# A change to a kernel

A Trainium2 kernel in raw Bass. Each change is traced through the code before it is run; then its result is given, and at the end why.

## The inputs

From the reference program:

~~~python
kernel_name = 'mk_vit_tower_cls_d2_tok_img1024_r4_51289d'
~~~

The reference program's inputs, by name, type and shape:

~~~text
x: float32 [4, 1, 512, 256]
cls_tok: float32 [1, 1, 256]
L0_tok_w_qkv: float32 [768, 256]
L0_tok_b_qkv: float32 [768]
L0_tok_w_out: float32 [256, 256]
L0_tok_b_out: float32 [256]
L0_attn_wq_w: float32 [256, 256]
L0_attn_wq_b: float32 [256]
L0_attn_wk_w: float32 [256, 256]
L0_attn_wk_b: float32 [256]
L0_attn_wv_w: float32 [256, 256]
L0_attn_wv_b: float32 [256]
L0_attn_wo_w: float32 [256, 256]
L0_attn_wo_b: float32 [256]
L0_ffn_moe_router: float32 [256, 8]
L0_ffn_moe_w13: float32 [8, 256, 1024]
L0_ffn_moe_w2: float32 [8, 512, 256]
L1_attn_Wq: float32 [256, 256]
L1_attn_bq: float32 [256]
L1_attn_Wk: float32 [256, 256]
L1_attn_bk: float32 [256]
L1_attn_Wv: float32 [256, 256]
L1_attn_bv: float32 [256]
L1_attn_Wo: float32 [256, 256]
L1_attn_bo: float32 [256]
L1_ffn_gate_wi: float32 [256, 1024]
L1_ffn_gate_bi: float32 [1024]
L1_ffn_gate_wo: float32 [1024, 256]
L1_ffn_gate_bo: float32 [256]
L1_ffn_exp_wi: float32 [8, 256, 1024]
L1_ffn_exp_bi: float32 [8, 1024]
L1_ffn_exp_wo: float32 [8, 1024, 256]
L1_ffn_exp_bo: float32 [8, 256]
~~~

## The kernel

This version passes the check below. Parts that the changes do not touch are left out, as marked.

~~~python
from contextlib import ExitStack, contextmanager
from itertools import groupby
import numpy as np
import concourse.bass as bass
from concourse import mybir
F32 = mybir.dt.float32
BF16 = mybir.dt.bfloat16
U32 = mybir.dt.uint32
I32 = mybir.dt.int32
ALU = mybir.AluOpType
ACT = mybir.ActivationFunctionType
AX_X = mybir.AxisListType.X
P = 128
B = 4
S = 512
D = 256
DC = D // P
NH = 16
HD = D // NH
NQ = S // P
NT = B * NQ
G = 4
HG = NH // G
STRIP = 32
SPLIT = 3
Q_ORDER = (2, 1, 0, 0, 0, 1)
K_ORDER = (0, 0, 0, 1, 2, 1)
PARTS = len(Q_ORDER)
NLOADS = len(list(groupby(Q_ORDER))) + len(list(groupby(K_ORDER))) + 1
E = 8
EPS = 1e-5
MASKED = -1e30
TAKEN = -3e38
K_TOP = 32
# ... lines 35 to 45 left out
EARLY = 3
FINISH_AFTER = 4
class Chip:
# ... lines 49 to 61 left out
        for dst, src in pairs:
            eng.dma_start(dst, src).then_inc(self.fetched, 16)
        self.fetches += len(pairs)
    def sbuf(self, stack, name, shape, dt):
        return stack.enter_context(self.nc.sbuf_tensor(name, shape, dt))
    def psum(self, stack, name, shape, dt=F32):
        return stack.enter_context(self.nc.psum_tensor(name, shape, dt))
    def sem(self, stack, name):
        sem = self.nc.alloc_semaphore(name)
        if stack is not self.stack:
            self.stage_sems.append(sem)
        return sem
def constants(c):
    nc = c.nc
    c.ident = c.sbuf(c.stack, "ident", [P, P], F32)
    c.ident_bf = c.sbuf(c.stack, "ident_bf", [P, P], BF16)
    c.mask_qk = c.sbuf(c.stack, "mask_qk", [P, P], BF16)
    c.mask_kq = c.sbuf(c.stack, "mask_kq", [P, P], BF16)
    c.pick_cls = c.sbuf(c.stack, "pick_cls", [B, B, P], F32)
    c.before = c.sbuf(c.stack, "before", [P, P], BF16)
# ... lines 82 to 88 left out
    with c.stage() as st:
        filled = c.sem(st, "const_filled")
        with nc.Block() as block:
            @block.gpsimd
            def _(pool):
# ... lines 94 to 104 left out
                pool.affine_select(out=c.mask_kq[:, :], in_=c.mask_kq[:, :], compare_op=ALU.is_ge, fill=MASKED,
                                   base=0, pattern=[[1, P]], channel_multiplier=-1).then_inc(filled, 1)
# ... lines 107 to 111 left out
                pool.memset(c.before[:, :], 1.0).then_inc(filled, 1)
# ... lines 113 to 118 left out
                pool.iota(c.steps[:, :], pattern=[[P, NT + 1]], base=0, channel_multiplier=0,
                          allow_small_or_imprecise_dtypes=True).then_inc(filled, 1)
                pool.wait_ge(filled, 17)
                pool.affine_select(out=c.before[:, :], in_=c.before[:, :], compare_op=ALU.is_gt, fill=0.0,
                                   base=0, pattern=[[1, P]], channel_multiplier=-1).then_inc(filled, 1)
                pool.affine_select(out=c.valid[:, NT:NT + 1], in_=c.valid[:, NT:NT + 1], compare_op=ALU.is_ge,
                                   fill=0.0, base=B - 1, pattern=[[0, 1]], channel_multiplier=-1).then_inc(filled, 1)
                pool.wait_ge(filled, 19)
def load_step(sp, c, b, g, q, k, v, loaded):
    heads = slice(g * HG, g * HG + HG)
    for dst, parts, order in ((q, c.qd[b], Q_ORDER), (k, c.kd[k.shape[2]][b], K_ORDER)):
        at = 0
        for part, run in groupby(order):
            n = len(list(run))
            src = parts[part:part + 1, :, heads, :]
            if n > 1:
                src = src.broadcast_to([n, HD, HG, dst.shape[2]])
# ... lines 136 to 145 stand in the diff
        hi = c.sbuf(st, f"{tag}_hi", [P, 4, S + 1], BF16)
        mid = c.sbuf(st, f"{tag}_mid", [P, 4, S + 1], BF16)
# ... lines 148 to 153 stand in the diff
            plain = c.sbuf(st, f"{tag}_plain", [P, 2, S], F32)
        ps = c.psum(st, f"{tag}_ps", [P, 2, S])
        ps_rot = c.psum(st, f"{tag}_ps_rot", [P, 2, S])
        ps_v = c.psum(st, f"{tag}_ps_v", [P, 2, S])
        ps_c = c.psum(st, f"{tag}_ps_c", [P, 2, S])
# ... lines 159 to 165 left out
        rest_ok = c.sem(st, f"{tag}_rest_ok")
        mid_ok = c.sem(st, f"{tag}_mid_ok")
        lo_ok = c.sem(st, f"{tag}_lo_ok")
        stored = [c.sem(st, f"{tag}_stored{i}") for i in range(4)]
# ... lines 170 to 175 stand in the diff
        block = st.enter_context(nc.Block())
        def span(k):
            return slice(0 if cls and k // 2 == 1 else 1, S + 1)
        @block.sync
        def _(sp):
            for i in range(4):
                sp.sem_inc(stored[i], 16)
            for b in range(B):
                for k in range(4):
                    which, gg = k // 2, k % 2
                    dst = (c.qd, c.kd[S + 1 if cls else S])[which]
                    for part, (tile, ok, free) in enumerate(((hi, hi_ok, 0), (mid, mid_ok, 0), (lo, lo_ok, 2))):
                        sp.wait_ge(ok, b * 4 + (k + 1 + free))
# ... lines 189 to 198 stand in the diff
        def _(pe):
            pe.wait_ge(c.fetched, fetched)
            if cls:
# ... lines 202 to 209 left out
            for b in range(B):
                for k in range(4):
                    which, gg = k // 2, k % 2
                    pe.wait_ge(full_ok, b * 4 + (k + 1))
                    for ch in range(DC):
                        mm = pe.matmul(ps[:, k % 2, :], w[:, ch, which * D + gg * P:which * D + gg * P + P],
                                       c.xt[:, ch, b, 1:S + 1], start=ch == 0, stop=ch == DC - 1)
                    if rope:
                        at = (3 + which) * D + gg * P
# ... lines 219 to 228 left out
        def _(dve):
# ... lines 230 to 235 left out
            if cls:
                dve.wait_ge(cls_mm, 1)
                for gg in range(DC):
                    dve.tensor_scalar(kcls[:, gg, :], ps_c[:, 0, gg * B:gg * B + B], qkb[:, gg, 1:2], None,
# ... lines 240 to 245 stand in the diff
                dve.wait_ge(tables, 2)
            per_image = 4 * turns + (2 if cls else 0)
            def split(b, k):
# ... lines 249 to 251 left out
                dve.tensor_tensor(rest[:, k % 2, span(k)], full[:, k % 2, span(k)], hi[:, k, span(k)],
                                  ALU.subtract).then_inc(rest_ok, 1)
                n = b * NQ + k
                dve.wait_ge(v_mm, n + 1)
                dve.tensor_tensor(va[:, bass.ds(n, 1), :, 0:HD].rearrange("p a h d -> p (a h) d"),
                                  ps_v[:, k % 2, 0:D].rearrange("p (h d) -> p h d", d=HD),
                                  vb[:, :].rearrange("p (h d) -> p h d", d=HD), ALU.add).then_inc(v_ok, 1)
            def image(b, before):
                done = 0
                for k in range(4):
# ... lines 262 to 265 left out
                    if cls and which == 1:
                        dve.tensor_copy(full[:, k % 2, 0:1], kcls[:, gg, bass.ds(b, 1)]).then_inc(turn_ok, 1)
                        done += 1
                    if rope:
                        dve.scalar_tensor_tensor(out=plain[:, k % 2, :], in0=ps[:, k % 2, :],
                                                 scalar=qkb[:, gg, which:which + 1], in1=cos[:, which, :],
                                                 op0=ALU.add, op1=ALU.mult).then_inc(turn_ok, 1)
# ... lines 273 to 293 left out
        def _(act):
            def second_part(b, k):
                act.wait_ge(rest_ok, b * 4 + (k + 3))
                act.activation(mid[:, k, span(k)], rest[:, k % 2, span(k)], ACT.Copy).then_inc(mid_ok, 1)
            def image(b, before):
                for k in range(4):
                    act.wait_ge(full_ok, b * 4 + (k + 3))
                    act.wait_ge(stored[k], b * step_stores + 16)
                    act.activation(hi[:, k, span(k)], full[:, k % 2, span(k)], ACT.Copy).then_inc(hi_ok, 1)
                    if k:
                        second_part(b, k - 1)
                    elif before:
                        second_part(b - 1, 3)
            image(0, False)
            with act.Fori(1, B) as b:
                image(b, True)
            second_part(B - 1, 3)
        @block.gpsimd
        def _(pool):
# ... lines 313 to 318 stand in the diff
                    pool.tensor_tensor(lo[:, k, span(k)], rest[:, k % 2, span(k)], mid[:, k, span(k)],
                                       ALU.subtract).then_inc(lo_ok, 1)
def attend(c, tag, causal, clear=False, fetch=()):
    nc = c.nc
    k0 = 1 if causal else 0
    units = NQ * HG
    plan = FIRST_PASS[causal]
    with c.stage() as st:
        qs = [c.sbuf(st, f"{tag}_qs{i}", [P, HG, S], BF16) for i in range(G)]
        ks = [c.sbuf(st, f"{tag}_ks{i}", [P, HG, S + k0], BF16) for i in range(G)]
        vs = [c.sbuf(st, f"{tag}_vs{i}", [P, NQ, P], F32) for i in range(G)]
        et = c.sbuf(st, f"{tag}_et", [P, 2, HG, S], F32)
        pv_rows = c.sbuf(st, f"{tag}_pv_rows", [P, S], F32)
        rowmax = c.sbuf(st, f"{tag}_rowmax", [P, 2, units], F32)
        top = c.sbuf(st, f"{tag}_top", [P, units], F32)
        cls_raw = c.sbuf(st, f"{tag}_cls_raw", [P, units], F32)
# ... lines 335 to 337 left out
        p_cls = c.sbuf(st, f"{tag}_p_cls", [P, 2, units], F32)
        v_cls = c.sbuf(st, f"{tag}_v_cls", [P, B, D], F32)
        cls_part = c.sbuf(st, f"{tag}_cls_part", [P, NQ, HG, HD], F32)
        raw = c.sbuf(st, f"{tag}_raw", [P, NQ, HG, HD], F32)
        den = c.sbuf(st, f"{tag}_den", [P, units], F32)
        rden = c.sbuf(st, f"{tag}_rden", [P, units], F32)
        ps_st = c.psum(st, f"{tag}_ps_st", [P, HG, S])
        ps_s = c.psum(st, f"{tag}_ps_s", [P, 2, S])
        ps_pv = c.psum(st, f"{tag}_ps_pv", [P, S])
# ... lines 347 to 349 left out
        loaded = [c.sem(st, f"{tag}_loaded{i}") for i in range(G)]
        ready = c.sem(st, f"{tag}_ready")
        vcls_mm = c.sem(st, f"{tag}_vcls_mm")
        cls_row = c.sem(st, f"{tag}_cls_row")
        s_mm = c.sem(st, f"{tag}_s_mm")
        max_ok = c.sem(st, f"{tag}_max_ok")
        neg_chain = c.sem(st, f"{tag}_neg_chain")
        fin_chain = c.sem(st, f"{tag}_fin_chain")
        vcls_ok = c.sem(st, f"{tag}_vcls_ok")
        neg_ok = c.sem(st, f"{tag}_neg_ok")
# ... lines 360 to 366 left out
        pv_mm = c.sem(st, f"{tag}_pv_mm")
        pv_out = c.sem(st, f"{tag}_pv_out")
        bt_mm = c.sem(st, f"{tag}_bt_mm")
        fin_ok = c.sem(st, f"{tag}_fin_ok")
        block = st.enter_context(nc.Block())
        def keys(qt):
            return (qt + 1) * P if causal else S
        def q_from(kt):
            return kt * P if causal else 0
        def over_steps(eng, step):
            step(0, 0, False, True, True)
            with eng.Fori(0, B - 1) as b:
                for g in range(1, G + 1):
                    step(b, g, True, True, True)
            for g in range(1, G):
                step(B - 1, g, True, g + 1 < G, g + 2 < G)
# ... lines 383 to 442 left out
            def values(b, g, kt):
                pe.wait_ge(exp_ok, b * (G * 8) + (g * 8 + 2 * kt + 4))
                if kt == 0:
                    pe.wait_ge(fin_ok, b * G + (g + 1))
                for h in range(HG):
                    mm = pe.matmul(ps_pv[h * STRIP:h * STRIP + STRIP, q_from(kt):],
                                   vs[g % G][:, kt, h * STRIP:h * STRIP + STRIP],
                                   et[:, kt % 2, h, q_from(kt):], start=kt == 0, stop=kt == NQ - 1)
                mm.then_inc(pv_mm, 1)
# ... lines 452 to 458 left out
                def scores(n):
                    if more:
                        score_units(b, g + 1, range(ahead[0], ahead[0] + n))
                    ahead[0] += n
# ... lines 463 to 512 left out
            def step(b, g, before, more, more2):
                for kt in range(NQ):
                    act.wait_ge(pv_mm, b * (G * NQ) + (g * NQ + kt + 1))
                    for pr in range(2):
                        act.wait_ge(st_mm, b * (G * 8) + (g * 8 + 2 * kt + pr + 1))
                        act.activation(et[:, kt % 2, 2 * pr:2 * pr + 2, q_from(kt):],
                                       ps_st[:, 2 * pr:2 * pr + 2, q_from(kt):], ACT.Exp).then_inc(exp_ok, 1)
                act.wait_ge(pv_mm, b * (G * NQ) + (g * NQ + NQ + 2))
                act.activation(pv_rows[:, :], ps_pv[:, :], ACT.Copy).then_inc(pv_out, 1)
                if more:
                    neg_copy(b, g + 1)
                if more and causal:
                    cls_exp(b, g + 1)
# ... lines 526 to 533 left out
        def _(dve):
# ... lines 535 to 542 left out
            def negate(b, g):
                base = b * (G * n_neg) + g * n_neg
                dve.wait_ge(max_ok, b * (G * units) + (g * units + units + 2))
                src = rowmax[:, g % 2, :]
                if causal:
                    dve.wait_ge(cls_mm, b * G + (g + 1))
                    dve.tensor_copy(cls_raw[:, :], ps_cls[:, 0:units]).then_inc(neg_chain, 1)
                    dve.wait_ge(neg_chain, base + 1)
                    dve.tensor_tensor(top[:, :], src, cls_raw[:, :], ALU.max).then_inc(neg_chain, 1)
                    dve.wait_ge(neg_chain, base + 2)
                    src = top[:, :]
                dve.tensor_scalar(neg[:, :, 0], src, -1.0, None, ALU.mult).then_inc(neg_chain, 1)
                dve.wait_ge(neg_chain, base + (3 if causal else 1))
                dve.scalar_tensor_tensor(out=neg[:, :, 1], in0=src, scalar=-1.0, in1=neg[:, :, 0],
                                         op0=ALU.mult, op1=ALU.subtract).then_inc(neg_ok, 1)
                if causal:
                    dve.wait_ge(neg_ok, b * G + (g + 2))
                    dve.tensor_tensor(neg_sum[:, :], neg[:, :, 0], neg[:, :, 1], ALU.add).then_inc(neg_chain, 1)
                    dve.wait_ge(neg_chain, base + 4)
                    dve.wait_ge(pcls_ok, b * G + (g + 1))
                    dve.tensor_tensor(cls_score[:, :], cls_raw[:, :], neg_sum[:, :], ALU.add
                                      ).then_inc(sc_ok, 1)
# ... lines 565 to 599 left out
            def step(b, g, before, more, more2):
                if more:
                    maxima(b, g + 1, range(EARLY, EARLY + FINISH_AFTER))
                if before:
                    finish(b, g - 1)
                if more:
                    maxima(b, g + 1, range(EARLY + FINISH_AFTER, units))
                    negate(b, g + 1)
                if more2:
                    maxima(b, g + 2, range(EARLY - 1))
                if more:
                    neg_copy(b, g + 1)
                if more2:
                    maxima(b, g + 2, range(EARLY - 1, EARLY))
            dve.memset(neg[:, :, :], 0.0).then_inc(ready, 1)
            for i in range(2):
                dve.memset(ks[i][PARTS * HD:P, :, :], 1.0).then_inc(ready, 1)
            dve.wait_ge(ready, G + 1)
            dve.sem_inc(max_ok, 2)
            dve.sem_inc(pv_mm, 2)
            dve.sem_inc(fin_ok, 1)
            dve.sem_inc(neg_ok, 1)
            dve.sem_inc(pcls_ok, 1)
            if causal:
                dve.wait_ge(vcls_mm, 1)
                dve.tensor_copy(v_cls[:, :, :], ps_st[:, :, 0:D]).then_inc(vcls_ok, 1)
                dve.tensor_copy(c.ctx[0:B, NT, :], c.vcls[:, :]).then_inc(cls_row, 1)
            maxima(0, 0, range(units))
            negate(0, 0)
            maxima(0, 1, range(EARLY - 1))
            neg_copy(0, 0)
# ... lines 631 to 919 stand in the diff
    tiles = NT + (1 if cls else 0)
    with c.stage() as st:
        wo = c.sbuf(st, f"{tag}_wo", [P, DC, D], F32)
# ... lines 923 to 930 left out
        xn = keep if keep is not None else c.sbuf(st, f"{tag}_xn", [P, n_all, D], F32)
        ps_t = c.psum(st, f"{tag}_ps_t", [P, 2, S])
        ps_o = c.psum(st, f"{tag}_ps_o", [P, 2, S])
        ps_x = c.psum(st, f"{tag}_ps_x", [P, 2, S])
        w_in = c.sem(st, f"{tag}_wo_in")
        t_mm = c.sem(st, f"{tag}_t_mm")
        t_out = c.sem(st, f"{tag}_t_out")
# ... lines 938 to 958 left out
            def turn(n):
                r = rows(n)
                if n >= 2:
                    pe.wait_ge(t_out, n - 1)
                for ch in range(DC):
                    mm = pe.transpose(ps_t[:, n % 2, ch * P:ch * P + r], c.ctx[0:r, n, ch * P:ch * P + P],
                                      c.ident[0:r, 0:r])
                mm.then_inc(t_mm, 1)
# ... lines 967 to 1064 left out
        both = c.sbuf(st, f"{tag}_both", [P, n_all, E], BF16)
        base = c.sbuf(st, f"{tag}_base", [P, n_all + 1, E], F32)
        begin = c.sbuf(st, f"{tag}_begin", [P, E + 1], F32)
        tiles = c.sbuf(st, f"{tag}_tiles", [P, E], F32)
# ... lines 1069 to 1071 left out
        mine = c.sbuf(st, f"{tag}_mine", [P, 2, n_all, E], F32)
        at = c.sbuf(st, f"{tag}_at", [P, 2, n_all], F32)
# ... lines 1074 to 1155 left out
        rows = c.sbuf(st, f"{tag}_rows", [P, 2, D], F32)
# ... lines 1157 to 1346 left out
        rows = c.sbuf(st, f"{tag}_rows", [P, 2, D], F32)
# ... lines 1348 to 1839 left out
def norm(c, tag, fetch):
    nc = c.nc
    with c.stage() as st:
# ... lines 1843 to 1847 left out
        ps_t = c.psum(st, f"{tag}_ps_xt", [P, 2, S])
# ... lines 1849 to 1854 left out
        t_mm = c.sem(st, f"{tag}_xt_mm")
        t_out = c.sem(st, f"{tag}_xt_out")
# ... lines 1857 to 1876 left out
        def _(pe):
            for n in range(NT + 1):
# ... lines 1879 to 1885 left out
                mm.then_inc(t_mm, 1)
        @block.scalar
        def _(act):
            act.wait_ge(aggr_ok, NT + 1)
            act.wait_ge(eps_ok, 1)
            act.activation(rstd[:, :], mv[:, :, 1], ACT.Sqrt, bias=eps[:, 0:1]).then_inc(std_ok, 1)
            for n in range(NT + 1):
                act.wait_ge(t_mm, n + 1)
                src = ps_t[:, n % 2, 0:DC * P].rearrange("p (c t) -> p c t", c=DC)
                if n < NT:
                    at = 1 + (n % NQ) * P
                    act.activation(c.xt[:, :, n // NQ, at:at + P], src, ACT.Copy).then_inc(t_out, 1)
                else:
                    act.activation(c.xt[:, :, :, 0], src[:, :, 0:B], ACT.Copy).then_inc(t_out, 1)
# ... lines 1900 to 1905 left out
def program(nc, a, out):
    with ExitStack() as stack:
        c = Chip(nc, stack)
        c.qd = nc.dram_tensor("q_parts", [B, SPLIT, HD, NH, S], BF16, kind="Internal").ap()
# ... lines 1910 to 1915 stand in the diff
        c.h = c.sbuf(stack, "h", [P, NT + 1, D], F32)
        c.vcls = c.sbuf(stack, "vcls", [B, D], F32)
        c.row = c.sbuf(stack, "row", [P, 2, NT + 1], U32)
# ... lines 1919 to 1922 left out
        c.ctx = c.sbuf(stack, "ctx", [P, NT + 1, D], F32)
        with ExitStack() as wide:
# ... lines 1925 to 1929 left out
            load_patches(c, a["x_t"], a["cls"], get_tok)
            project(c, "tok", *w_tok, cls=False)
# ... lines 1932 to 1986 left out
    scale = np.float32(2500.0) ** (np.float32(2.0) * np.arange(half, dtype=np.float32) / np.float32(HD))
# ... lines 1988 to 2019 left out
~~~

## The check

Each version is built for the chip and then run in the instruction-level simulator with its race detector on. The run must end, and the outputs must be finite and agree with the reference within bounds. A version can fail by a data race, a semaphore race, a deadlock, NaN or inf, wrong values, a read of memory that it has not written, or a refusal by the build. The simulator fills memory that was never written with NaN and refuses most reads of bytes that still belong to an earlier tile.

## Change 1, to the kernel above

~~~diff
--- before.py
+++ after.py
@@ -136,10 +136,12 @@
             sp.dma_start(dst[at * HD:(at + n) * HD, :, :], src.rearrange("i d h t -> (i d) h t") if n == 1 else src
                          ).then_inc(loaded, 16)
             at += n
-    sp.dma_start(v[:, :, :], c.vd[b, g]).then_inc(loaded, 16)
+    if v is not None:
+        sp.dma_start(v[:, :, :], c.vd[b, g]).then_inc(loaded, 16)
 def project(c, tag, w, qkb, vb, cls, rope=None):
     nc = c.nc
     turns = 2 if rope else 0
+    by_position = cls and not rope
     with c.stage() as st:
         full = c.sbuf(st, f"{tag}_full", [P, 2, S + 1], F32)
         rest = c.sbuf(st, f"{tag}_rest", [P, 2, S + 1], F32)
@@ -148,6 +150,7 @@
         lo = c.sbuf(st, f"{tag}_lo", [P, 4, S + 1], BF16)
         kcls = c.sbuf(st, f"{tag}_kcls", [P, DC, B], F32)
         va = c.sbuf(st, f"{tag}_va", [P, NT, NH, STRIP], F32)
+        vc = c.sbuf(st, f"{tag}_vc", [B, NH, STRIP], F32)
         if rope:
             cos, sin = rope
             turned = c.sbuf(st, f"{tag}_turned", [P, 2, S], F32)
@@ -170,6 +173,8 @@
         v_mm = c.sem(st, f"{tag}_v_mm")
         v_ok = c.sem(st, f"{tag}_v_ok")
         v_ones = c.sem(st, f"{tag}_v_ones")
+        vc_ones = c.sem(st, f"{tag}_vc_ones")
+        vc_ok = c.sem(st, f"{tag}_vc_ok")
         v_out = c.sem(st, f"{tag}_v_out")
         step_stores = 16 * SPLIT
         fetched = 16 * c.fetches
@@ -189,10 +194,21 @@
                         sp.dma_start(dst[b, part, :, gg * 8:gg * 8 + 8, :].rearrange("d h t -> h d t"),
                                      tile[:, k, span(k)]).then_inc(stored[k], 16)
                 sp.wait_ge(v_ok, 2 + (b + 1) * NQ)
-                for g in range(G):
-                    sp.dma_start(c.vd[b, g], va[:, b * NQ:b * NQ + NQ, g * HG:g * HG + HG, :].rearrange(
-                        "p n h s -> p n (h s)")).then_inc(v_out, 16)
-            sp.wait_ge(v_out, 16 * G * B)
+                if by_position:
+                    rows = va[:, b * NQ:b * NQ + NQ, :, :].rearrange("p n (g h) s -> p n g (h s)", g=G)
+                    sp.dma_start(c.vp[b, :, 0:1, 1:, :].rearrange("g p n w -> p n g w"), rows[P - 1:P]
+                                 ).then_inc(v_out, 16)
+                    for g in range(G):
+                        sp.dma_start(c.vp[b, g, 1:, 0:NQ, :], rows[0:P - 1, :, g, :]).then_inc(v_out, 16)
+                else:
+                    for g in range(G):
+                        sp.dma_start(c.vd[b, g], va[:, b * NQ:b * NQ + NQ, g * HG:g * HG + HG, :].rearrange(
+                            "p n h s -> p n (h s)")).then_inc(v_out, 16)
+            if by_position:
+                sp.wait_ge(vc_ok, 1)
+                sp.dma_start(c.vp[:, :, 0, 0, :], vc[:, :, :].rearrange("b (g h) s -> b g (h s)", g=G)
+                             ).then_inc(v_out, 16)
+            sp.wait_ge(v_out, 16 * (G * B + (B + 1 if by_position else 0)))
             for i in range(4):
                 sp.wait_ge(stored[i], 16 + B * step_stores)
         @block.tensor
@@ -240,6 +256,9 @@
                                       ALU.add).then_inc(cls_done, 1)
                 dve.tensor_tensor(c.vcls[:, :], ps_c[0:B, 1, 0:D], vb[0:B, :], ALU.add).then_inc(cls_done, 1)
                 dve.wait_ge(cls_done, DC + 1)
+            if by_position:
+                dve.wait_ge(vc_ones, 2)
+                dve.tensor_copy(vc[:, :, 0:HD], c.vcls[:, :].rearrange("b (h d) -> b h d", d=HD)).then_inc(vc_ok, 1)
             if rope:
                 dve.tensor_scalar(cos[:, 0, :], cos[:, 0, :], QSCALE, None, ALU.mult).then_inc(tables, 1)
                 dve.tensor_scalar(sin[:, 0, :], sin[:, 0, :], QSCALE, None, ALU.mult).then_inc(tables, 1)
@@ -313,6 +332,10 @@
             pool.memset(va[:, :, :, :], 0.0).then_inc(v_ones, 1)
             pool.wait_ge(v_ones, 1)
             pool.memset(va[:, :, :, HD:HD + 1], 1.0).then_inc(v_ones, 1)
+            if by_position:
+                pool.memset(vc[:, :, :], 0.0).then_inc(vc_ones, 1)
+                pool.wait_ge(vc_ones, 1)
+                pool.memset(vc[:, :, HD:HD + 1], 1.0).then_inc(vc_ones, 1)
             with pool.Fori(0, B) as b:
                 for k in range(4):
                     pool.wait_ge(mid_ok, b * 4 + (k + 1))
@@ -631,289 +654,294 @@
             maxima(0, 1, range(EARLY - 1, EARLY))
             over_steps(dve, step)
             finish(B - 1, G - 1)
+def load_by_position(sp, c, b, g, v, loaded):
+    sp.dma_start(v[:, 0:NQ, :], c.vp[b, g, :, 0:NQ, :]).then_inc(loaded, 16)
+    sp.dma_start(v[0:1, NQ:, :], c.vp[b, g, 0:1, NQ:, :]).then_inc(loaded, 16)
 def attend_top(c, tag):
     nc = c.nc
-    units = NQ * HG
-    pairs = units // 2
-    rounds = K_TOP // 8
-    ops = 2 * rounds
+    QS = STRIP
+    per_step = S // QS
+    units = B * G * per_step
+    blocks = units // 4
     WIDE = S + 1
+    SLOTS = 3
+    KEPT = 8
     with c.stage() as st:
         qs = [c.sbuf(st, f"{tag}_qs{i}", [P, HG, S], BF16) for i in range(2)]
         ks = [c.sbuf(st, f"{tag}_ks{i}", [P, HG, WIDE], BF16) for i in range(2)]
-        vs = [c.sbuf(st, f"{tag}_vs{i}", [P, NQ, P], F32) for i in range(2)]
-        largest = c.sbuf(st, f"{tag}_largest", [P, 4, rounds, 8], F32)
-        raw = c.sbuf(st, f"{tag}_raw", [P, 4, WIDE], F32)
+        vs = [c.sbuf(st, f"{tag}_vs{i}", [P, NQ + 1, P], F32) for i in range(2)]
+        raw8 = c.sbuf(st, f"{tag}_raw8", [P, 4, 8], F32)
+        neg_max = c.sbuf(st, f"{tag}_neg_max", [P, 4], F32)
+        e8 = c.sbuf(st, f"{tag}_e8", [P, 4, 8], F32)
+        next8 = c.sbuf(st, f"{tag}_next8", [P, 2, 3, 8], F32)
+        e = c.sbuf(st, f"{tag}_e", [P, KEPT, WIDE], F32)
         left = c.sbuf(st, f"{tag}_left", [P, 4, WIDE], F32)
-        neg_max = c.sbuf(st, f"{tag}_neg_max", [P, 4], F32)
-        e_all = c.sbuf(st, f"{tag}_e_all", [P, 4, WIDE], F32)
-        e_left = c.sbuf(st, f"{tag}_e_left", [P, 2, WIDE], F32)
-        prob = c.sbuf(st, f"{tag}_prob", [P, 2, HG, WIDE], F32)
-        prob_t = c.sbuf(st, f"{tag}_prob_t", [P, 2, HG, S], F32)
+        prob_t = c.sbuf(st, f"{tag}_prob_t", [P, 2, NQ, HG, P], F32)
+        tail_t = c.sbuf(st, f"{tag}_tail_t", [1, 2, P], F32)
         pv_rows = c.sbuf(st, f"{tag}_pv_rows", [P, P], F32)
-        back = c.sbuf(st, f"{tag}_back", [P, HG, STRIP], F32)
-        v_cls = c.sbuf(st, f"{tag}_v_cls", [P, B, D], F32)
-        cls_part = c.sbuf(st, f"{tag}_cls_part", [P, HG, HD], F32)
-        den = c.sbuf(st, f"{tag}_den", [P, NT, NH], F32)
+        ctx = c.sbuf(st, f"{tag}_raw_ctx", [P, NT, NH, HD + 1], F32)
         rden = c.sbuf(st, f"{tag}_rden", [P, NT, NH], F32)
-        ps_s = c.psum(st, f"{tag}_ps_s", [P, 2, 2 * S])
+        ps = c.psum(st, f"{tag}_ps_s", [P, (1 + SLOTS) * S])
         ps_t = c.psum(st, f"{tag}_ps_pt", [P, 2, S])
-        ps_pv = c.psum(st, f"{tag}_ps_pv", [P, S])
-        ps_back = c.psum(st, f"{tag}_ps_back", [P, S])
+        ps_pv = c.psum(st, f"{tag}_ps_pv", [P, 2, P])
+        ps_back = ps[:, 0:P]
+        ps_tail = ps[0:1, P:2 * P]
         loaded = [c.sem(st, f"{tag}_loaded{i}") for i in range(2)]
-        vcls_mm = c.sem(st, f"{tag}_vcls_mm")
-        vcls_ok = c.sem(st, f"{tag}_vcls_ok")
+        masks_ok = c.sem(st, f"{tag}_masks_ok")
         s_mm = c.sem(st, f"{tag}_s_mm")
-        raw_ok = c.sem(st, f"{tag}_raw_ok")
+        max_ok = c.sem(st, f"{tag}_max_ok")
+        neg_ok = c.sem(st, f"{tag}_neg_ok")
+        e_ok = c.sem(st, f"{tag}_e_ok")
+        e8_ok = c.sem(st, f"{tag}_e8_ok")
         pick = c.sem(st, f"{tag}_pick")
-        neg_ok = c.sem(st, f"{tag}_neg_ok")
-        all_ok = c.sem(st, f"{tag}_all_ok")
         left_ok = c.sem(st, f"{tag}_left_ok")
+        pad_ok = c.sem(st, f"{tag}_pad_ok")
         prob_ok = c.sem(st, f"{tag}_prob_ok")
         t_mm = c.sem(st, f"{tag}_pt_mm")
         t_out = c.sem(st, f"{tag}_pt_out")
+        tail_ok = c.sem(st, f"{tag}_tail_ok")
         pv_mm = c.sem(st, f"{tag}_pv_mm")
         pv_out = c.sem(st, f"{tag}_pv_out")
         bt_mm = c.sem(st, f"{tag}_bt_mm")
         back_ok = c.sem(st, f"{tag}_back_ok")
-        part_ok = c.sem(st, f"{tag}_part_ok")
-        fin_ok = c.sem(st, f"{tag}_fin_ok")
-        scale_ok = c.sem(st, f"{tag}_scale_ok")
+        den_ok = c.sem(st, f"{tag}_den_ok")
+        ctx_ok = c.sem(st, f"{tag}_ctx_ok")
         block = st.enter_context(nc.Block())
-        def keys(qt):
-            return (qt + 1) * P
-        def row(i, qt):
-            return ps_s[:, i, S - 1:S + keys(qt)]
-        def unit(b, g, u):
-            return b * (G * units) + (g * units + u)
-        def group(b, g, qt):
-            return b * (G * NQ) + (g * NQ + qt)
-        def picked(b, g, k, j, i):
-            return b * (G * pairs * 2 * ops) + ((g * pairs + k) * 2 * ops + 2 * j + i + 1 + 4 * ops)
-        def ahead(do, b, g, k, more):
-            if k + 2 < pairs:
-                do(b, g, k + 2)
-            elif more:
-                do(b, g + 1, k + 2 - pairs)
-        def with_before(b, g, before):
-            for k in range(pairs):
-                yield k, ((b, g, k - 1) if k else (b, g - 1, pairs - 1) if before else None)
-        def over_steps(eng, step):
-            step(0, 0, False, True)
-            with eng.Fori(0, B - 1) as b:
-                for g in range(1, G + 1):
-                    step(b, g, True, True)
-            for g in range(1, G):
-                step(B - 1, g, True, g + 1 < G)
+        def at(U):
+            return U // per_step, U % per_step
+        def keys(U):
+            return 1 + QS * (U % per_step + 1)
+        def row(U):
+            base = (1 + U % SLOTS) * S
+            return ps[:, base - 1:base + S] if keys(U) > S else ps[:, base:base + keys(U)]
+        def chunks(U):
+            return U % per_step // 4 + 1
         @block.sync
         def _(sp):
             for s in range(B * G):
                 b, g = s // G, s % G
                 if s >= 2:
-                    sp.wait_ge(pv_mm, 2 + NQ * (s - 1))
-                load_step(sp, c, b, g, qs[s % 2], ks[s % 2], vs[s % 2], loaded[s % 2])
+                    sp.wait_ge(pv_mm, NQ * (s - 1))
+                load_step(sp, c, b, g, qs[s % 2], ks[s % 2], None, loaded[s % 2])
+                load_by_position(sp, c, b, g, vs[s % 2], loaded[s % 2])
         @block.tensor
         def _(pe):
-            def score_pair(b, g, k):
-                q, kk = qs[g % 2], ks[g % 2]
-                qt = 2 * k // HG
-                if k == 0:
-                    pe.wait_ge(loaded[g % 2], b * (32 * NLOADS) + 16 * NLOADS * (g // 2 + 1))
-                for i in range(2):
-                    h = (2 * k + i) % HG
-                    pe.wait_ge(raw_ok, unit(b, g, 2 * k + i + 1))
-                    lhs = q[0:PARTS * HD, h, qt * P:qt * P + P]
-                    pe.matmul(ps_s[:, i, S - 1:S], lhs, kk[0:PARTS * HD, h, 0:1], start=True, stop=True)
-                    pe.matmul(ps_s[:, i, S:S + keys(qt)], lhs, kk[0:PARTS * HD, h, 1:1 + keys(qt)],
-                              start=True, stop=False)
-                    pe.matmul(ps_s[:, i, S + qt * P:S + qt * P + P], c.ident_bf[:, :], c.mask_qk[:, :],
-                              start=False, stop=True).then_inc(s_mm, 1)
-            def turn_pair(b, g, k):
-                qt = 2 * k // HG
-                for i in range(2):
-                    u = 2 * k + i
-                    pe.wait_ge(prob_ok, unit(b, g, u + 5))
-                    pe.wait_ge(t_out, unit(b, g, u + 1))
-                    for ch in range(qt + 1):
-                        mm = pe.transpose(ps_t[:, i, ch * P:ch * P + P],
-                                          prob[:, qt % 2, u % HG, 1 + ch * P:1 + ch * P + P], c.ident[:, :])
-                    mm.then_inc(t_mm, 1)
-            def values(b, g, qt):
-                pe.wait_ge(t_out, unit(b, g, qt * HG + HG + 2))
-                for ch in range(qt + 1):
-                    for h in range(HG):
-                        mm = pe.matmul(ps_pv[h * STRIP:h * STRIP + STRIP, 0:P],
-                                       vs[g % 2][:, ch, h * STRIP:h * STRIP + STRIP],
-                                       prob_t[:, qt % 2, h, ch * P:ch * P + P], start=ch == 0, stop=ch == qt)
+            def scores(U):
+                s, j = at(U)
+                q, k = qs[s % 2], ks[s % 2]
+                own = keys(U) - QS
+                base = (1 + U % SLOTS) * S
+                if j == 0:
+                    pe.wait_ge(loaded[s % 2], 16 * (NLOADS + 1) * (s // 2 + 1))
+                if U >= SLOTS:
+                    pe.wait_ge(e_ok, U - SLOTS + 1)
+                for h in range(HG):
+                    lanes = slice(QS * h, QS * h + QS)
+                    mine = slice(QS * j, QS * j + QS)
+                    first = 0
+                    if own + QS > S:
+                        pe.matmul(ps[lanes, base - 1:base], q[0:PARTS * HD, h, mine], k[0:PARTS * HD, h, 0:1],
+                                  start=True, stop=True)
+                        first = 1
+                    pe.matmul(ps[lanes, base:base + own - first], q[0:PARTS * HD, h, mine],
+                              k[0:PARTS * HD, h, first:own], start=True, stop=True)
+                    mm = pe.matmul(ps[lanes, base + own - first:base + own - first + QS], q[:, h, mine],
+                                   k[:, h, own:own + QS], start=True, stop=True)
+                mm.then_inc(s_mm, 1)
+            def turn(U):
+                s, j = at(U)
+                J = j // 4
+                pe.wait_ge(pad_ok, U + 1)
+                pe.wait_ge(prob_ok, U + 1)
+                if U >= 2:
+                    pe.wait_ge(t_out, U - 1)
+                if j % 4 == 3:
+                    if U >= 4:
+                        pe.wait_ge(tail_ok, U // 4)
+                    pe.transpose(ps_tail, e[:, U % KEPT, P * (J + 1):P * (J + 1) + 1], c.ident[:, :])
+                for ch in range(J + 1):
+                    mm = pe.transpose(ps_t[:, U % 2, ch * P:ch * P + P], e[:, U % KEPT, ch * P:ch * P + P],
+                                      c.ident[:, :])
+                mm.then_inc(t_mm, 1)
+            def values(n):
+                s, J = n // NQ, n % NQ
+                v = vs[s % 2]
+                pe.wait_ge(t_out, 4 * n + 4)
+                pe.wait_ge(tail_ok, n + 1)
+                if n >= 2:
+                    pe.wait_ge(pv_out, n - 1)
+                for h in range(HG):
+                    lanes = slice(QS * h, QS * h + QS)
+                    for ch in range(J + 1):
+                        pe.matmul(ps_pv[lanes, n % 2, :], v[:, ch, lanes], prob_t[:, n % 2, ch, h, :],
+                                  start=ch == 0, stop=False)
+                    mm = pe.matmul(ps_pv[lanes, n % 2, P - QS:P], v[0:1, J + 1, lanes], tail_t[:, n % 2, lanes],
+                                   start=False, stop=True)
                 mm.then_inc(pv_mm, 1)
-                pe.wait_ge(pv_out, group(b, g, qt + 1))
-                pe.transpose(ps_back[:, 0:P], pv_rows[:, :], c.ident[:, :]).then_inc(bt_mm, 1)
-            def use(b, g, k):
-                turn_pair(b, g, k)
-                if 2 * k % HG == HG - 2:
-                    values(b, g, 2 * k // HG)
-            def step(b, g, before, more):
-                for k, last in with_before(b, g, before):
-                    ahead(score_pair, b, g, k, more)
-                    if last:
-                        use(*last)
-            for b in range(B):
-                mm = pe.matmul(ps_s[:, b // 2, b % 2 * S:b % 2 * S + D], c.pick_cls[:, b, :], c.vcls[:, :],
-                               start=True, stop=True)
-            mm.then_inc(vcls_mm, 1)
-            pe.wait_ge(vcls_ok, 2)
-            score_pair(0, 0, 0)
-            score_pair(0, 0, 1)
-            over_steps(pe, step)
-            use(B - 1, G - 1, pairs - 1)
+                pe.wait_ge(pv_out, n + 1)
+                if n:
+                    pe.wait_ge(back_ok, n)
+                pe.transpose(ps_back, pv_rows[:, :], c.ident[:, :]).then_inc(bt_mm, 1)
+            def use(U):
+                turn(U)
+                if U % 4 == 3:
+                    values(U // 4)
+            pe.wait_ge(masks_ok, 2 + 2 * HG)
+            for U in range(4):
+                scores(U)
+            for U in range(4, units, 2):
+                scores(U)
+                if U >= 6:
+                    use(U - 6)
+                    use(U - 5)
+                scores(U + 1)
+            for U in range(units - 4, units):
+                use(U)
         @block.scalar
         def _(act):
-            def copy_pair(b, g, k):
-                qt = 2 * k // HG
-                for i in range(2):
-                    act.wait_ge(s_mm, unit(b, g, 2 * k + i + 1))
-                    act.wait_ge(pick, picked(b, g, k, 1, i) - 4 * ops)
-                    act.wait_ge(all_ok, unit(b, g, 2 * k + i + 1))
-                    act.activation(raw[:, 2 * (k % 2) + i, 0:1 + keys(qt)], row(i, qt), ACT.Copy
-                                   ).then_inc(raw_ok, 1)
-            def use(b, g, k):
-                qt = 2 * k // HG
-                w = 1 + keys(qt)
-                for i in range(2):
-                    u = 2 * k + i
-                    act.wait_ge(t_mm, unit(b, g, u + 9))
-                    act.wait_ge(pv_mm, group(b, g, qt + 1))
-                    act.activation(prob_t[:, qt % 2, u % HG, 0:w - 1], ps_t[:, i, 0:w - 1], ACT.Copy
-                                   ).then_inc(t_out, 1)
-                if 2 * k % HG == HG - 2:
-                    act.wait_ge(pv_mm, group(b, g, qt + 3))
-                    act.activation(pv_rows[:, :], ps_pv[:, 0:P], ACT.Copy).then_inc(pv_out, 1)
-                    act.wait_ge(bt_mm, group(b, g, qt + 1))
-                    act.wait_ge(fin_ok, group(b, g, qt + 1))
-                    act.activation(back[:, :, :], ps_back[:, 0:P].rearrange("p (h s) -> p h s", s=STRIP),
-                                   ACT.Copy).then_inc(back_ok, 1)
-            def step(b, g, before, more):
-                for k, last in with_before(b, g, before):
-                    qt = 2 * k // HG
-                    w = 1 + keys(qt)
-                    for i in range(2):
-                        u, j = 2 * k + i, 2 * (k % 2) + i
-                        act.wait_ge(neg_ok, unit(b, g, u + 5))
-                        act.wait_ge(prob_ok, unit(b, g, u + 1))
-                        act.activation(e_all[:, j, 0:w], raw[:, j, 0:w], ACT.Exp, bias=neg_max[:, j:j + 1]
-                                       ).then_inc(all_ok, 1)
-                    ahead(copy_pair, b, g, k, more)
-                    for i in range(2):
-                        u, j = 2 * k + i, 2 * (k % 2) + i
-                        act.wait_ge(pick, picked(b, g, k, ops - 1, i))
-                        act.wait_ge(prob_ok, unit(b, g, u + 3))
-                        act.activation(e_left[:, i, 0:w], left[:, j, 0:w], ACT.Exp, bias=neg_max[:, j:j + 1]
-                                       ).then_inc(left_ok, 1)
-                    if last:
-                        use(*last)
-            act.sem_inc(raw_ok, 2)
-            act.sem_inc(all_ok, 4)
-            act.sem_inc(left_ok, 4)
-            act.sem_inc(t_out, 2)
-            act.wait_ge(vcls_ok, 2)
-            copy_pair(0, 0, 0)
-            copy_pair(0, 0, 1)
-            over_steps(act, step)
-            use(B - 1, G - 1, pairs - 1)
+            def expo(U):
+                if U >= KEPT:
+                    act.wait_ge(t_mm, U - KEPT + 1)
+                act.wait_ge(neg_ok, U + 1)
+                act.activation(e[:, U % KEPT, 0:keys(U)], row(U), ACT.Exp, bias=neg_max[:, U % 4:U % 4 + 1]
+                               ).then_inc(e_ok, 1)
+                act.activation(e8[:, U % 4, :], raw8[:, U % 4, :], ACT.Exp, bias=neg_max[:, U % 4:U % 4 + 1]
+                               ).then_inc(e8_ok, 1)
+            def turned(U):
+                s, j = at(U)
+                J, n = j // 4, U // 4
+                act.wait_ge(t_mm, U + 1)
+                if n >= 2:
+                    act.wait_ge(pv_mm, n - 1)
+                if j % 4 == 3:
+                    act.activation(tail_t[:, n % 2, :], ps_tail, ACT.Copy).then_inc(tail_ok, 1)
+                act.activation(prob_t[:, n % 2, 0:J + 1, :, QS * (j % 4):QS * (j % 4) + QS],
+                               ps_t[:, U % 2, 0:P * (J + 1)].rearrange("p (c h q) -> p c h q", h=HG, q=QS),
+                               ACT.Copy).then_inc(t_out, 1)
+            def returned(n):
+                s, J = n // NQ, n % NQ
+                b, g = s // G, s % G
+                act.wait_ge(pv_mm, n + 1)
+                if n:
+                    act.wait_ge(bt_mm, n)
+                act.activation(pv_rows[:, :], ps_pv[:, n % 2, :], ACT.Copy).then_inc(pv_out, 1)
+                act.wait_ge(bt_mm, n + 1)
+                act.activation(ctx[:, b * NQ + J, g * HG:g * HG + HG, :],
+                               ps_back.rearrange("p (h s) -> p h s", s=STRIP)[:, :, 0:HD + 1], ACT.Copy
+                               ).then_inc(back_ok, 1)
+            def use(U):
+                turned(U)
+                if U % 4 == 3:
+                    returned(U // 4)
+            expo(0)
+            expo(1)
+            for U in range(2, units, 2):
+                expo(U)
+                expo(U + 1)
+                if U >= 4:
+                    use(U - 4)
+                    use(U - 3)
+            use(units - 2)
+            use(units - 1)
         @block.gpsimd
         def _(pool):
-            def use(b, g, k):
-                qt = 2 * k // HG
-                w = 1 + keys(qt)
-                for i in range(2):
-                    u = 2 * k + i
-                    pool.wait_ge(left_ok, unit(b, g, u + 5))
-                    pool.wait_ge(t_mm, unit(b, g, u + 1))
-                    pool.wait_ge(fin_ok, group(b, g, qt + 1))
-                    pool.tensor_tensor(prob[:, qt % 2, u % HG, 0:w], e_all[:, 2 * (k % 2) + i, 0:w],
-                                       e_left[:, i, 0:w], ALU.subtract).then_inc(prob_ok, 1)
-            def finish(b, g, qt):
-                p_cls = prob[:, qt % 2, :, 0:1]
-                image, columns = b + g // G, slice(g % G * HG * HD, (g % G + 1) * HG * HD)
-                n = image * NQ + qt
-                pool.wait_ge(prob_ok, unit(b, g, qt * HG + HG + 4))
-                pool.nop(nofuse=True)
-                pool.tensor_tensor(cls_part[:, :, :], p_cls.broadcast_to([P, HG, HD]),
-                                   v_cls[:, bass.ds(image, 1), columns].rearrange("p a (h d) -> p (a h) d", d=HD),
-                                   ALU.mult).then_inc(part_ok, 1)
-                pool.wait_ge(back_ok, group(b, g, qt + 1))
-                pool.wait_ge(part_ok, 2 * group(b, g, qt) + 1)
-                pool.nop(nofuse=True)
-                pool.tensor_tensor(den[:, bass.ds(n, 1), g % G * HG:g % G * HG + HG].rearrange("p a h -> p (a h)"),
-                                   back[:, :, HD], prob[:, qt % 2, :, 0], ALU.add).then_inc(part_ok, 1)
-                pool.wait_ge(part_ok, 2 * group(b, g, qt) + 2)
-                pool.nop(nofuse=True)
-                pool.tensor_tensor(c.ctx[:, bass.ds(n, 1), columns].rearrange("p a (h d) -> p (a h) d", d=HD),
-                                   back[:, :, 0:HD], cls_part[:, :, :], ALU.add).then_inc(fin_ok, 1)
-            def step(b, g, before, more):
-                for k, last in with_before(b, g, before):
-                    for i in range(2):
-                        u, j = 2 * k + i, 2 * (k % 2) + i
-                        pool.wait_ge(pick, picked(b, g, k, 0, i))
-                        pool.wait_ge(left_ok, unit(b, g, u + 1))
-                        pool.nop(nofuse=True)
-                        pool.tensor_scalar(neg_max[:, j:j + 1], largest[:, j, 0, 0:1], -1.0, None, ALU.mult
-                                           ).then_inc(neg_ok, 1)
-                    if last:
-                        if last[2] % 2 == 0 and (before or k > 1):
-                            finish(*((last[0], last[1], last[2] // 2 - 1) if last[2] else
-                                     (last[0], last[1] - 1, NQ - 1)))
-                        use(*last)
-            pool.sem_inc(prob_ok, 4)
-            pool.sem_inc(fin_ok, 1)
-            pool.wait_ge(vcls_ok, 2)
-            over_steps(pool, step)
-            use(B - 1, G - 1, pairs - 1)
-            finish(B - 1, G - 1, NQ - 1)
+            def negate(U):
+                pool.wait_ge(max_ok, U + 1)
+                if U >= 4:
+                    pool.wait_ge(e8_ok, U - 3)
+                pool.tensor_scalar(neg_max[:, U % 4:U % 4 + 1], raw8[:, U % 4, 0:1], -1.0, None, ALU.mult
+                                   ).then_inc(neg_ok, 1)
+            def pad(U):
+                if U >= KEPT:
+                    pool.wait_ge(t_mm, U - KEPT + 1)
+                if keys(U) < P * chunks(U):
+                    pool.memset(e[:, U % KEPT, keys(U):P * chunks(U)], 0.0).then_inc(pad_ok, 1)
+                else:
+                    pool.sem_inc(pad_ok, 1)
+            def subtract(U):
+                w = keys(U)
+                pool.wait_ge(left_ok, U + 1)
+                pool.tensor_tensor(e[:, U % KEPT, 0:w], e[:, U % KEPT, 0:w], left[:, U % 4, 0:w], ALU.subtract
+                                   ).then_inc(prob_ok, 1)
+            def scale(b):
+                pool.wait_ge(den_ok, b + 1)
+                for n in range(b * NQ, b * NQ + NQ):
+                    pool.tensor_tensor(c.ctx[:, n, :].rearrange("p (h d) -> p h d", d=HD), ctx[:, n, :, 0:HD],
+                                       rden[:, n, :].rearrange("p (h a) -> p h a", a=1).broadcast_to([P, NH, HD]),
+                                       ALU.mult).then_inc(ctx_ok, 1)
+            for U in range(4):
+                pad(U)
+            negate(0)
+            negate(1)
+            for U in range(2, units, 2):
+                if U >= 4:
+                    subtract(U - 4)
+                    subtract(U - 3)
+                negate(U)
+                negate(U + 1)
+                if U + 2 < units:
+                    pad(U + 2)
+                    pad(U + 3)
+                if U % (units // B) == 8 and U > 8:
+                    scale(U // (units // B) - 1)
+            subtract(units - 2)
+            subtract(units - 1)
+            scale(B - 1)
         @block.vector
         def _(dve):
-            def step(b, g):
-                for k in range(pairs):
-                    qt = 2 * k // HG
-                    w = 1 + keys(qt)
-                    for j in range(ops):
-                        for i in range(2):
-                            u, at = 2 * k + i, 2 * (k % 2) + i
-                            src = raw[:, at, 0:w] if j < 2 else left[:, at, 0:w]
-                            if j == 0:
-                                dve.wait_ge(raw_ok, unit(b, g, u + 3))
-                                dve.wait_ge(pick, picked(b, g, k, ops - 1, i) - 4 * ops)
-                                dve.wait_ge(neg_ok, unit(b, g, u + 1))
-                            else:
-                                dve.wait_ge(pick, picked(b, g, k, j - 1, i))
-                            if j == 1:
-                                dve.wait_ge(left_ok, unit(b, g, u + 1))
-                            dve.nop(nofuse=True)
-                            if j % 2 == 0:
-                                ins = dve.max(largest[:, at, j // 2, :], src)
-                            else:
-                                ins = dve.match_replace(left[:, at, 0:w], largest[:, at, j // 2, :], src, TAKEN)
-                            ins.then_inc(pick, 1)
-            dve.sem_inc(pick, 4 * ops)
-            dve.sem_inc(neg_ok, 4)
-            dve.sem_inc(t_mm, 8)
-            dve.sem_inc(pv_mm, 2)
-            dve.wait_ge(vcls_mm, 1)
+            def largest(U):
+                dve.wait_ge(s_mm, U + 1)
+                dve.max(raw8[:, U % 4, :], row(U)).then_inc(max_ok, 1)
+            def take_first(U):
+                w = keys(U)
+                dve.wait_ge(e_ok, U + 1)
+                dve.wait_ge(e8_ok, U + 1)
+                if U >= 4:
+                    dve.wait_ge(prob_ok, U - 3)
+                dve.match_replace(left[:, U % 4, 0:w], e8[:, U % 4, :], e[:, U % KEPT, 0:w], 0.0).then_inc(pick, 1)
+            def find(U, step):
+                dve.wait_ge(pick, U // 2 * 12 + 2 * (step - 1) + 1 + U % 2)
+                dve.max(next8[:, U % 2, step // 2, :], left[:, U % 4, 0:keys(U)]).then_inc(pick, 1)
+            def take(U, step):
+                w = keys(U)
+                dve.wait_ge(pick, U // 2 * 12 + 2 * (step - 1) + 1 + U % 2)
+                ins = dve.match_replace(left[:, U % 4, 0:w], next8[:, U % 2, step // 2 - 1, :], left[:, U % 4, 0:w], 0.0)
+                ins.then_inc(left_ok if step == 6 else pick, 1)
+            def denominators(b):
+                dve.wait_ge(back_ok, NQ * G * (b + 1))
+                tiles = slice(b * NQ, b * NQ + NQ)
+                dve.reciprocal(rden[:, tiles, :], ctx[:, tiles, :, HD]).then_inc(den_ok, 1)
             for i in range(2):
-                dve.tensor_copy(v_cls[:, 2 * i:2 * i + 2, :], ps_s[:, i, :].rearrange("p (a n) -> p a n", a=2)[:, :, 0:D]
-                                ).then_inc(vcls_ok, 1)
-            dve.tensor_copy(c.ctx[0:B, NT, :], c.vcls[:, :]).then_inc(scale_ok, 1)
-            with dve.Fori(0, B) as b:
-                for g in range(G):
-                    step(b, g)
-            dve.wait_ge(fin_ok, 1 + B * G * NQ)
-            dve.reciprocal(rden[:, :, :], den[:, :, :]).then_inc(scale_ok, 1)
-            dve.wait_ge(scale_ok, 2)
-            for n in range(NT):
-                ctx_n = c.ctx[:, n, :].rearrange("p (h d) -> p h d", d=HD)
-                dve.tensor_tensor(ctx_n, ctx_n,
-                                  rden[:, n, :].rearrange("p (h a) -> p h a", a=1).broadcast_to([P, NH, HD]),
-                                  ALU.mult).then_inc(scale_ok, 1)
+                dve.tensor_copy(qs[i][PARTS * HD:P, :, :].rearrange("p h (a t) -> p (h a) t", t=QS),
+                                c.ident_bf[PARTS * HD:P, PARTS * HD:P].rearrange("p (a t) -> p a t", a=1).broadcast_to(
+                                    [QS, HG * per_step, QS])).then_inc(masks_ok, 1)
+                for h in range(HG):
+                    dve.tensor_copy(ks[i][PARTS * HD:P, h, 1:].rearrange("p (a t) -> p a t", t=QS),
+                                    c.mask_qk[PARTS * HD:P, PARTS * HD:P].rearrange("p (a t) -> p a t", a=1
+                                                                                    ).broadcast_to([QS, per_step, QS])
+                                    ).then_inc(masks_ok, 1)
+            dve.tensor_copy(c.ctx[0:B, NT, :], c.vcls[:, :]).then_inc(masks_ok, 1)
+            largest(0)
+            largest(1)
+            for U in range(0, units, 2):
+                pair = (U, U + 1)
+                for u in pair:
+                    take_first(u)
+                for u in pair:
+                    find(u, 1)
+                if U + 2 < units:
+                    largest(U + 2)
+                    largest(U + 3)
+                for step in (2, 4):
+                    for u in pair:
+                        take(u, step)
+                    for u in pair:
+                        find(u, step + 1)
+                for u in pair:
+                    take(u, 6)
+                if U % (units // B) == 6 and U > 6:
+                    denominators(U // (units // B) - 1)
+            denominators(B - 1)
 def attend_out(c, tag, wo_dram, bo_dram, residual, cls, keep=None, fetch=()):
     nc = c.nc
     n_all = NT + 1
@@ -1910,6 +1938,7 @@
         c.kd = {w: nc.dram_tensor(f"k{w}_parts", [B, SPLIT, HD, NH, w], BF16, kind="Internal").ap()
                 for w in (S, S + 1)}
         c.vd = nc.dram_tensor("v_rows", [B, G, P, NQ, P], F32, kind="Internal").ap()
+        c.vp = nc.dram_tensor("v_by_position", [B, G, P, NQ + 1, P], F32, kind="Internal").ap()
         c.xs = {t: nc.dram_tensor(f"{t}_xs", [TILES * P, D], F32, kind="Internal").ap() for t in ("moe", "last")}
         c.ys = {t: nc.dram_tensor(f"{t}_ys", [TILES * P, D], F32, kind="Internal").ap() for t in ("moe", "last")}
         constants(c)
~~~

### Trace

1. The diff, hunk by hunk.
- `load_step`: the v DMA becomes optional.
- `project`: adds `by_position`, `vc` [4,16,32], and semaphores `vc_ones` and `vc_ok`; the sync queue stores to `c.vp` instead of `c.vd`; new `v_out` total; DVE fills `vc`, Pool memsets it.
- `attend_top`: rewritten. One unit is now 32 queries by 4 heads. `ps` has 4 banks, `ps_t` 2, and `ps_pv` 1 KiB per partition. There are now rings `e` (8), `left` (4), `raw8`/`e8`/`neg_max` (4), `next8` (2), `prob_t` (2) and `tail_t` (2), with several new semaphores and Python loops on every engine.
- `program`: adds DRAM tensor `c.vp` [B,G,P,NQ+1,P].

2. Store counts in `project`. Each image makes 1 + 4 DMAs, so 20, and the `vc` store makes 21. The wait is 16*(16 + 5) = 16*21, which matches. Token n*128+p goes to position +1: rows 0..126 go to partitions 1..127 of chunk n, row 127 goes to partition 0 of chunk n+1, and cls goes to (0,0). `vc` is zeroed, then column 16 is set to 1 after `pool.wait_ge(vc_ones, 1)`. DVE copies after `vc_ones` 2 and `cls_done`, and `sp.wait_ge(vc_ok, 1)` guards the store. The calls that choose `by_position` are left out. The layout closes.

3. Loads. Q_ORDER has 4 runs and K_ORDER 4, so NLOADS = 9. Without v there are 8, plus 2 from `load_by_position`, giving 10 = NLOADS + 1, as PE waits. Reload of s waits `pv_mm` NQ*(s-1), which is values(4s-5), the last of step s-2. Closed.

4. Operand rows 96..127. `qs` takes a 32x32 identity per block and `ks` takes the mask from column 1 on. The 128-row matmul reads `k[:, own:own+32]` with own = 1+32j, so column 0 of those rows is never read. `masks_ok` reaches 2 + 8 = 10 before PE starts. Closed.

5. Score extents. For j=0, own=1, so the columns are 0:1 then 1:33. For j=7, own=225 then 32 more. For j=15, keys=513, with one column at base-1, 480 from base and 32 more ending at base+512. Each matmul stays in one bank.

6. Does column base-1 meet another reader's bank? For U=31, base=1024, so column 1023 lies in unit 30's bank. `scores(31)` waits only `e_ok` 29, while `largest(30)` may be reading that bank. The bytes are disjoint, but the Trainium skill's PSUM page asks for guarding by bank and quadrant, and no printed wait orders these two. This is a possible collision, dependent on timing. The same holds for `ps_tail` of turn(11) against the read of column 511 in row(15).

7. `pad_ok`. Units 0, 1 and 2 increment on memset completion, while unit 3 uses `pool.sem_inc(pad_ok, 1)`. A sequencer-only increment waits for dispatch and not completion, by the PSUM page's warning on trailing nops. It can therefore overtake memset 2. Does the transpose then read unfilled bytes? turn(2) also waits `prob_ok` 3, from subtract(2), issued later on the same Pool; each Q7 core starts it only after its own share of the memset, so the data is covered. The mixed count remains a possible semaphore complaint.

8. DVE chain. Each pair makes 12 `pick` increments: take_first 1,2; find1 3,4; take2 5,6; find3 7,8; take4 9,10; find5 11,12. take(U,6) waits 12p+11+i and increments `left_ok`. The reuse of `left` waits `prob_ok` U-3. `raw8` slot U+4 is rewritten after `take_first(U)` has waited `e8_ok`. These close.

9. PV accumulation. Each head owns one quadrant. The ch=0 matmul starts, later chunks add, and the one-row tail adds onto columns 96:128 whose bits are set. The other half of the bank has been drained, since values(n-1) waited `pv_out` n. This closes.

10. Steady state of the pipeline. PE at U=6: scores(6), use(0), use(1), scores(7). ACT at U=4: expo(4), expo(5), use(0), use(1). turned(0) waits `t_mm` 1, from turn(0) in PE trip 6. scores(6) needs `e_ok` 4, from expo(3), which is done. Pool trip 4 gives subtract(0) and subtract(1). A middle trip such as U=128 has the same shape: PE use(122), use(123); ACT use(124), use(125); Pool subtract(124), subtract(125). `pad(130)` waits `t_mm` 123, from turn(122), available. No cycle in the middle.

11. Last trips. units = 4*4*16 = 256, and `range(4, units, 2)` ends at U=254. PE there issues scores(254), use(248), use(249), scores(255). Then `for U in range(units - 4, units): use(U)` starts at use(252). Does anything issue use(250) or use(251)? The guarded calls cover 0..249 and the tail covers 252..255, so neither is issued. PE makes 250 + 4 = 254 turns at most and never runs values(62).

12. The ACT loop ends with use(250), use(251); its tail is `use(units - 2)`, `use(units - 1)`, so 252 and 253 are absent. The Pool loop ends with subtract(250), subtract(251); its tail is subtract(254), subtract(255), so 252 and 253 are absent there as well. `prob_ok` ends at 254.

13. Values at the stall. After use(249), `t_mm` is 250 and ACT has finished turned(249), so `t_out` is 250. PE reaches turn(252): `pad_ok` 253 is met by pads, and `prob_ok` 253 can be met by subtract(254) as the 253rd increment. Then `pe.wait_ge(t_out, U - 1)` asks for 251. ACT stands in turned(250) at `act.wait_ge(t_mm, U + 1)`, asking for 251. The only increment to 251 would come from turn(252), behind the PE wait. Each waits for the other.

14. Can another engine free them? `t_mm` is incremented only by PE and `t_out` only by ACT, and no initial `sem_inc` on either remains in the new code. DVE later stops at `denominators(3)`, asking `back_ok` 64, while values(62) is never issued. Pool stops in `scale(3)` on `den_ok` 4. Could an earlier stall hide this? DVE's last `prob_ok` wait, for U=255, is 252: subtract(250), subtract(251) give 252, so the pipeline does reach its end.

15. Ranking. The PSUM bank overlap of step 6 and the increment mixture of step 7 could be met earlier, but both depend on timing or on how strictly the check treats them. The circular wait at `t_out` 251 against `t_mm` 251 is certain on every schedule that gets there. The forecast is a hang at the end of `attend_top`.

Verdict before the run: it deadlocks (chance of passing: 3 in 100).

### Result

The version failed with a data race.

~~~text
PsumBankConflict: PSUM bank conflict (core 0): PE WRITE(top_ps_s) and the earlier DVE READ(top_ps_s) both use PSUM bank 0, partitions 0-31, and nothing orders them: the earlier instruction is DVE instruction #1581 and engine PE is only synchronized with DVE instructions through #1575.
Prior Instruction I-19174 : DVE Max wait:S[top_s_mm]>=16 out=[dt.float32@top_raw8_set+24:[[32, 128], [1, 8]]] in=[dt.float32@top_ps_s_set+511:[[2048, 128], [1, 513]]]  update:S[top_max_ok]++1
Current Instruction I-10066 :  PE Matmult wait:S[top_tail_ok]>=2 out=[dt.float32@top_ps_s_set+128:[[2048, 1], [1, 128]]] in=[dt.float32@ident_set:[[128, 128], [1, 128]], dt.float32@top_e_set+1923:[[4104, 128], [1, 1]]] start_tensor_calc=True stop_tensor_calc=True is_transpose=True tile_size=(128, 32) tile_position=(0, 0) 
~~~

## Trying a fix

Step 6 found it: I-10066 is turn(11)'s transpose into `ps_tail`, I-19174 is largest(15) reading from column 511, both in bank 0. The repair must separate these and order the columns borrowed between score slots; the short tails of steps 11 and 12 are mended too.

~~~diff
--- before.py
+++ after.py
@@ -682,9 +682,9 @@
         ctx = c.sbuf(st, f"{tag}_raw_ctx", [P, NT, NH, HD + 1], F32)
         rden = c.sbuf(st, f"{tag}_rden", [P, NT, NH], F32)
-        ps = c.psum(st, f"{tag}_ps_s", [P, (1 + SLOTS) * S])
+        ps = c.psum(st, f"{tag}_ps_s", [P, (2 + SLOTS) * S])
         ps_t = c.psum(st, f"{tag}_ps_pt", [P, 2, S])
         ps_pv = c.psum(st, f"{tag}_ps_pv", [P, 2, P])
-        ps_back = ps[:, 0:P]
-        ps_tail = ps[0:1, P:2 * P]
+        ps_back = ps[:, (1 + SLOTS) * S:(1 + SLOTS) * S + P]
+        ps_tail = ps[0:1, (1 + SLOTS) * S + P:(1 + SLOTS) * S + 2 * P]
         loaded = [c.sem(st, f"{tag}_loaded{i}") for i in range(2)]
         masks_ok = c.sem(st, f"{tag}_masks_ok")
@@ -735,5 +735,5 @@
                     pe.wait_ge(loaded[s % 2], 16 * (NLOADS + 1) * (s // 2 + 1))
                 if U >= SLOTS:
-                    pe.wait_ge(e_ok, U - SLOTS + 1)
+                    pe.wait_ge(e_ok, U if keys(U) > S else U - 1 if keys(U - 2) > S else U - SLOTS + 1)
                 for h in range(HG):
                     lanes = slice(QS * h, QS * h + QS)
@@ -796,5 +796,5 @@
                     use(U - 5)
                 scores(U + 1)
-            for U in range(units - 4, units):
+            for U in range(units - 6, units):
                 use(U)
         @block.scalar
@@ -842,6 +842,6 @@
                     use(U - 4)
                     use(U - 3)
-            use(units - 2)
-            use(units - 1)
+            for U in range(units - 4, units):
+                use(U)
         @block.gpsimd
         def _(pool):
@@ -885,6 +885,6 @@
                 if U % (units // B) == 8 and U > 8:
                     scale(U // (units // B) - 1)
-            subtract(units - 2)
-            subtract(units - 1)
+            for U in range(units - 4, units):
+                subtract(U)
             scale(B - 1)
         @block.vector
~~~

`ps_back` and `ps_tail` get bank 4, which no score row reads. A 513-column row now waits for the previous unit's exponential, and the unit two later waits for that row's, so borrowed banks have ordered users. PSUM grows to 15 KiB, or eight padded banks. The waited exponentials precede the waiting scores, so no cycle appears, and the tails reach unit 255. The mixed `pad_ok` increments and unseen later stages remain the risk. Chance of passing: 80 in 100.

The patched version passed the check.

In the patched version the check found no unordered bank use, and the run ended; it was not run on a chip. Moving `ps_back` and `ps_tail` cures the reported fault. The new `e_ok` waits and the longer tails were not tested alone. Around 513-key units `scores` now waits for a later exponential. Where a 513-key unit has `U % SLOTS` 0, the borrowed bank 0 has no other user, so for it and the unit two later the old count `U - SLOTS + 1` would do.

## Why change 1 failed

The Trainium skill's PSUM page decides this: engines must be kept apart by bank and quadrant, even on disjoint columns. The old kernel gave each score row two banks of its own and `ps_back` its own tensor, so a row that began one column early met no other user. If two engines overlap on a chip, it raises `PSUM_COLLISION` and can corrupt the read (not run).

The trace in hindsight. Step 15 went wrong. Step 6 had already named the exact pair, but called it "dependent on timing", and step 15 ranked it behind the hang. The check reports missing order, whichever moment the engines run. In PE trip 16, `scores(16)` asks `e_ok` 14 and turn(11) asks `prob_ok` 12 and `tail_ok` 2. DVE issues `largest(15)` after take(11,6), and none of these waits implies that it is done. The report was thus due some 240 units before the hang.

Step 6's first pair, `scores(31)` against `largest(30)` in columns 512 to 1023, also stands by the code of change 1, though the failing run stopped before it. In the patched version `scores(31)` waits `e_ok` 31, which orders it.

The hang of steps 11 to 14 recounts correctly but was hidden by the earlier report. The patched version lacks it: PE's tail runs from `units - 6`, ACT's and Pool's from `units - 4`. Step 7's mixed `pad_ok` increments are unchanged there, and the check passed with them.

To carry over. When a PSUM operand reaches into a second bank, if only by one column, list every access to each of its banks in the same quadrants and follow the waits between each pair of engines. For a check that reports missing order, an unordered pair met early outranks a certain deadlock in the last trips.
